# A change to a kernel

A Trainium2 kernel in Tile. Each change is traced through the code before it is run; then its result is given, and at the end why.

## The inputs

From the reference program:

~~~python
kernel_name = 'mk_adaln_attn_ffn_d1_seqx_r4_589c89'
~~~

The reference program's inputs, by name, type and shape:

~~~text
x: float32 [8, 512, 256]
fside_16xSxS_0: float32 [16, 512, 512]
cond_64: float32 [8, 64]
mask_BxS_bk0: bool [8, 512]
L0_cond_g_in: float32 [256]
L0_cond_null_attn_bias: float32 [16]
L0_cond_Wq: float32 [256, 1024]
L0_cond_Wkv: float32 [256, 128]
L0_cond_Wo: float32 [1024, 256]
L0_cond_g_out: float32 [256]
L0_attn_Wq: float32 [256, 256]
L0_attn_bq: float32 [256]
L0_attn_Wdown: float32 [256, 64]
L0_attn_bdown: float32 [64]
L0_attn_Wup: float32 [64, 512]
L0_attn_bup: float32 [512]
L0_attn_Wout: float32 [256, 256]
L0_attn_bout: float32 [256]
L0_cond2_wt: float32 [8, 256]
L0_cond2_wg: float32 [8, 64]
L0_cond2_w_gate: float32 [8, 256, 128]
L0_cond2_w_up: float32 [8, 256, 128]
L0_cond2_w_down: float32 [8, 128, 256]
L0_cond2_sw_gate: float32 [256, 256]
L0_cond2_sw_up: float32 [256, 256]
L0_cond2_sw_down: float32 [256, 256]
L0_ffn_in_proj_w: float32 [768, 256]
L0_ffn_in_proj_b: float32 [768]
L0_ffn_out_proj_w: float32 [256, 256]
L0_ffn_out_proj_b: float32 [256]
L0_ffn_ln1_g: float32 [256]
L0_ffn_ln1_b: float32 [256]
L0_ffn_ln2_g: float32 [256]
L0_ffn_ln2_b: float32 [256]
L0_ffn_w_group: float32 [256, 4]
L0_ffn_b_group: float32 [4]
L0_ffn_w_expert: float32 [4, 256, 2]
L0_ffn_b_expert: float32 [4, 2]
L0_ffn_w1: float32 [8, 256, 512]
L0_ffn_b1: float32 [8, 512]
L0_ffn_w2: float32 [8, 512, 256]
L0_ffn_b2: float32 [8, 256]
~~~

## The kernel

This version passes the check below. Parts that the changes do not touch are left out, as marked.

~~~python
from contextlib import ExitStack
from itertools import chain
import concourse.bass as bass
import concourse.tile as tile
from concourse import mybir
from concourse.masks import make_identity
from concourse._compat import with_exitstack
F32 = mybir.dt.float32
U8 = mybir.dt.uint8
I32 = mybir.dt.int32
AF = mybir.ActivationFunctionType
ALU = mybir.AluOpType
AX = mybir.AxisListType
PSUM = bass.MemoryType.PSUM
P = 128
B, S, D = 8, 512, 256
NT = S // P
KD = D // P
H = 16
DH = 64
HD = 16
E = 8
F = 512
EPS = 1e-5
MASKED = -1.0e30
TILE_BITS = 8
TILE = 1 << TILE_BITS
TILES = (B * S - E) // TILE + E
ROW = 2 * D + 16
GB = 2
TILE1_BITS = 7
TILE1 = 1 << TILE1_BITS
TILES1 = ((2 * GB * S - E) // TILE1 + E + 1) // 2 * 2
# ... lines 34 to 36 left out
def tile_adaln_attn_ffn(ctx: ExitStack, tc: tile.TileContext, a: dict, out: bass.AP):
    nc = tc.nc
    def bc(ap, axis, n):
        v = ap.unsqueeze(axis)
        shape = list(v.shape)
        shape[axis] = n
        return v.to_broadcast(shape)
# ... lines 44 to 48 left out
    def weave(main, side, n):
        for _ in main:
            for _ in range(n):
                next(side, None)
        for _ in side:
# ... lines 54 to 74 left out
        return mv, rs
    def rows_of(vec, n=P):
        return vec.partition_broadcast(n)
    def cols_of(vec):
        return vec.rearrange("(k p) -> p k", p=P)
    mid = ctx.enter_context(tc.tile_pool(name="mid", bufs=1, reuse_waits="tile"))
# ... lines 81 to 97 stand in the diff
    with nc.allow_non_contiguous_dma(reason="narrow rows"):
        nc.sync.dma_start(w_chosen, a["w_route"].rearrange("(k p) n -> p k n", p=P))
    br_bc = mid.tile([P, 12], F32, name="br_bc", tag="br_bc")
    nc.scalar.dma_start(br_bc, rows_of(a["b_route"]))
    before = mid.tile([P, P], F32, name="before", tag="before")
    nc.gpsimd.memset(before, 1.0)
    nc.gpsimd.affine_select(
        out=before, in_=before, pattern=[[1, P]], compare_op=ALU.is_gt, fill=0.0, base=0, channel_multiplier=-1
    )
    every = mid.tile([P, P], F32, name="every", tag="every")
    nc.gpsimd.memset(every, 1.0)
    token_id = mid.tile([P, B, NT], I32, name="token_id", tag="token_id")
    nc.gpsimd.iota(token_id, pattern=[[P, B * NT]], base=0, channel_multiplier=1)
    e_base = mid.tile([P, E], F32, name="e_base", tag="e_base")
# ... lines 112 to 121 stand in the diff
    nc.gpsimd.memset(sofar1, 0.0)
    tile_no = mid.tile([P, max(TILES, TILES1)], F32, name="tile_no", tag="tile_no")
    nc.gpsimd.iota(
        tile_no,
        pattern=[[1, max(TILES, TILES1)]],
        base=0,
        channel_multiplier=0,
        allow_small_or_imprecise_dtypes=True,
# ... lines 130 to 136 stand in the diff
        nc.tensor.matmul(bank, every, total, start=True, stop=True)
        count = small([P, E], "count")
        nc.vector.tensor_copy(count, bank)
        n_i = small([P, E], "n_i", I32)
        nc.vector.tensor_scalar(n_i, count, size - 1.0, None, ALU.add)
        nc.vector.tensor_scalar(n_i, n_i, bits, None, ALU.arith_shift_right)
        n_t = small([P, E], "n_t")
# ... lines 144 to 160 stand in the diff
        nc.vector.tensor_tensor(of_t, is_e, bc(first, 1, n), ALU.mult)
# ... lines 162 to 173 stand in the diff
        return t
    def oh_wload(name, src, cols):
        n = src.shape[0] // P
        return oh_load(name, [P, n, cols], src.rearrange("(k p) n -> p k n", p=P))
    OH_STEPS = 29
    oh_w = {}
    def load_oh():
        with nc.allow_non_contiguous_dma(reason="small vectors by partition"):
# ... lines 182 to 194 left out
        its = list(its)
# ... lines 196 to 204 left out
    oh_done = [0] * B
    def over_heads():
        while oh_todo:
            yield from one_over_heads(*oh_todo.pop(0))
    def one_over_heads(i, b, row=None):
        def bank(shape, name):
            return oh_ps[-1].tile(shape, F32, name=name, tag="m")
        if row is None:
            rows = slice(b * S + i * P, b * S + (i + 1) * P)
            cn = ohp.tile([P, D], F32, name="cn", tag="cn", bufs=2)
            nc.sync.dma_start(cn, cn_d[rows, :])
            xi = ohp.tile([P, D], F32, name="xi", tag="xi", bufs=2)
            nc.sync.dma_start(xi, a["x"][b, i * P : (i + 1) * P, :])
        else:
            cn = row
        yield
        pct = bank([P, KD, P], "pct")
        for k in range(KD):
            nc.tensor.transpose(pct[:, k, :], cn[:, k * P : (k + 1) * P], ident)
        cT = ohp.tile([P, KD, P], F32, name="cT", tag="cT")
# ... lines 225 to 227 left out
        qk = ohp.tile([P, 2, H, HD], F32, name="qk", tag="qk")
        pq = bank([P, D], "pq_h")
# ... lines 230 to 232 left out
        pl = bank([64, P], "pl")
        for k in range(KD):
            nc.tensor.matmul(pl, oh_w["awd"][:, k, :], cT[:, k, :], start=(k == 0), stop=(k == KD - 1))
        lat = ohp.tile([64, P], F32, name="lat", tag="lat")
# ... lines 237 to 250 left out
        at = ohp.tile([P, H, H], F32, name="at", tag="at")
        oh = ohp.tile([P, H, HD], F32, name="oh", tag="oh", bufs=2)
        def products(dst, of):
            prs = {}
            for c in range(11):
                if c < 8:
                    pr = prs[c] = ohp.tile([P, 2, 16, 16], F32, name="pr", tag="prod", bufs=4)
# ... lines 258 to 267 left out
        nc.scalar.activation(at, at, AF.Exp, scale=HD**-0.5)
# ... lines 269 to 279 left out
        ohT = ohp.tile([P, KD, P], F32, name="ohT", tag="ohT")
        nc.scalar.copy(ohT, poT)
        px = bank([P, D], "px")
        for k in range(KD):
            nc.tensor.matmul(px, ohT[:, k, :], oh_w["awout"][:, k, :], start=(k == 0), stop=(k == KD - 1))
        if row is not None:
            pin(nc.vector.tensor_tensor(row, px, oh_w["bout"], ALU.add))
# ... lines 287 to 289 left out
        xo = ohp.tile([P, D], F32, name="xo", tag="xo", bufs=1)
        pin(nc.vector.tensor_tensor(xo, px, xi, ALU.add))
        nc.sync.dma_start(rows_d[rows, 0:D], xo)
        r = b % GB * S + i * P
        nc.sync.dma_start(x1_d[b // GB][r : r + P, :], xo)
# ... lines 295 to 298 left out
    early_keys = aw.tile([1, B, LAST * P], U8, name="early_keys", tag="early_keys")
    nc.sync.dma_start(early_keys, a["mask"][:, 0 : LAST * P].unsqueeze(0))
    kept_i = aw.tile([1, 1], I32, name="kept", tag="kept")
    nc.vector.tensor_reduce(kept_i, early_keys, AX.XY, ALU.max)
# ... lines 303 to 309 left out
    with nc.allow_non_contiguous_dma(reason="small vectors by partition"):
# ... lines 311 to 323 left out
    for k in range(KD):
        for g in range(2):
            pr = ohp.tile([P, 8, DH], F32, name="wn_pr", tag="prod", bufs=4)
            nc.vector.tensor_tensor(
                pr,
                wq[:, k, g * 512 : (g + 1) * 512].rearrange("p (h d) -> p h d", h=8),
                bc(nk_bc, 1, 8),
                ALU.mult,
            )
            nc.vector.tensor_reduce(
                wn[:, k, g].rearrange("p j hh -> p hh j"),
                pr.rearrange("p (hh j) d -> p hh j d", j=2),
                AX.X,
                ALU.add,
            )
    def hand_over(i, b, pc, mv, rs):
        cn = ohp.tile([P, D], F32, name="cn_out", tag="cn", bufs=2)
        nc.vector.tensor_scalar(cn, pc, mv[:, 0, 0:1], rs[:, 0:1], ALU.subtract, ALU.mult)
        nc.sync.dma_start(cn_d[b * S + i * P : b * S + (i + 1) * P, :], cn)
# ... lines 343 to 348 stand in the diff
            bp_ = ph.enter_context(tc.tile_pool(name="a_bias", bufs=5, reuse_waits="tile"))
            wk = ph.enter_context(tc.tile_pool(name="a_wk", bufs=2, reuse_waits="tile"))
            ps_s = ph.enter_context(tc.tile_pool(name="a_ps_s", bufs=2, space=PSUM))
            ps_t = ph.enter_context(tc.tile_pool(name="a_ps_t", bufs=2, space=PSUM))
            ps_o = ph.enter_context(tc.tile_pool(name="a_ps_o", bufs=2, space=PSUM))
            ps_m = ph.enter_context(tc.tile_pool(name="a_ps_m", bufs=2, space=PSUM))
            oh_ps.append(ps_m)
            def wtile(shape, name):
                return wp.tile(shape, F32, name=name, tag=name)
# ... lines 358 to 364 left out
            steps = [(i, bp) for i in range(NT) for bp in range(B // 2)]
# ... lines 366 to 369 left out
            nc.vector.tensor_reduce(sel_j, sela.rearrange("p (h c) -> p c h", h=4), AX.X, ALU.max)
            sel_h = wtile([8, 4], "sel_h")
            nc.vector.tensor_reduce(sel_h, sela.rearrange("p (h c) -> p h c", h=4), AX.X, ALU.max)
            kT = [kvp.tile([65, S], F32, name=f"kT{b}", tag=f"kT{b}") for b in range(B)]
            vs = [kvp.tile([P, NT, DH], F32, name=f"v{b}", tag=f"v{b}") for b in range(B)]
            for b in range(B):
                m8 = ohp.tile([65, S], U8, name="m8", tag="prod", bufs=4)
# ... lines 377 to 387 left out
            def cut_bias(i, gjs):
                for g, j in gjs:
                    d = bias[i, g, j][:, :, i * P :]
                    nc.gpsimd.affine_select(
                        out=d,
                        in_=d,
                        pattern=[[0, 4], [-1, P]],
                        compare_op=ALU.is_ge,
                        fill=MASKED,
                        base=0,
                        channel_multiplier=1,
                    )
            ready = {}
            def prepare(n):
                i, bp = steps[n]
                xp = x_pairs.pop(n)
# ... lines 404 to 406 left out
                for t in range(2):
                    nc.vector.tensor_scalar(
                        xh[:, t, :], xp[:, t, :], mv[:, t, 0:1], rs[:, t : t + 1], ALU.subtract, ALU.mult
# ... lines 410 to 415 left out
                xT = wk.tile([P, KD, 2 * P], F32, name="xT", tag="xT")
# ... lines 417 to 455 left out
            def queries(n, g):
                xT = ready[n][0]
# ... lines 458 to 476 left out
            def open_unit(x):
                n, g, bl = units[x]
# ... lines 479 to 483 left out
            def score(x, j, h):
                n, g, bl = units[x]
# ... lines 486 to 525 left out
            def apply(x, kt):
                n, g, bl = units[x]
# ... lines 528 to 540 left out
            def normalize(x):
                n, g, bl = units[x]
# ... lines 543 to 560 left out
            def divide(x):
                n, g, bl = units[x]
                f = state.pop(x)
                if g == 0:
                    oTs[n, bl] = wk.tile([P, 8, P], F32, name="oT", tag="oT", bufs=3)
# ... lines 566 to 568 left out
            def finish(x):
                n, g, bl = units[x]
# ... lines 571 to 604 left out
            def chores(x):
                n, g, bl = units[x]
                i, bp = steps[n]
                u = 2 * g + bl
                one, k = [], 0
# ... lines 610 to 624 left out
                two = iter(())
                if u == 0:
                    if n + 2 < len(steps):
                        load_x(n + 2)
                    two = queries(n, 1)
                    k += 2
                    if n + 1 < len(steps):
                        two = chain(two, prepare(n + 1))
                        k += 5
                elif u == 1 and n + 1 < len(steps):
                    two = queries(n + 1, 0)
# ... lines 636 to 643 left out
            for x, (n, g, bl) in enumerate(units):
                n_t = 2 * (steps[n][0] + 1)
# ... lines 646 to 687 left out
    def late_keys():
        with ExitStack() as ph:
            wp = ph.enter_context(tc.tile_pool(name="l_w", bufs=1, reuse_waits="tile"))
# ... lines 691 to 694 left out
            ps_m = ph.enter_context(tc.tile_pool(name="l_ps_m", bufs=2, space=PSUM))
            oh_ps.append(ps_m)
            tail = slice(LAST * P, S)
            PAIRS = B // 2
# ... lines 699 to 708 left out
            for g in range(2):
                for j in range(2):
                    nc.sync.dma_start(bias[:, g, j], bias_v[g, j, tail, :, tail])
                    nc.gpsimd.affine_select(
                        out=bias[:, g, j],
                        in_=bias[:, g, j],
                        pattern=[[0, 4], [-1, P]],
                        compare_op=ALU.is_ge,
                        fill=MASKED,
                        base=0,
                        channel_multiplier=1,
# ... lines 720 to 723 left out
            qTs = [
                [[wp.tile([65, 4, 2 * P], F32, name=f"qT{u}{g}{j}", tag=f"qT{u}{g}{j}") for j in range(2)] for g in range(2)]
# ... lines 726 to 733 left out
            pn = ps_m.tile([P, D], F32, name="pn", tag="m")
# ... lines 735 to 739 left out
            row = wp.tile([P, D], F32, name="row", tag="row")
# ... lines 741 to 758 left out
            def prepare(bp):
# ... lines 760 to 770 left out
                xT = wk.tile([P, KD, 2 * P], F32, name="xT", tag="xT")
# ... lines 772 to 832 left out
            def score(x, j):
                bp, g, bl = units[x]
# ... lines 835 to 871 left out
            def quotients(x):
                f = state[x]
                rc = f["rc"]
                nc.vector.tensor_tensor(rc, f["ngm"], f["ns"], ALU.subtract)
# ... lines 876 to 878 left out
                for j in range(2):
                    nc.vector.tensor_tensor(f[j], f[j], bc(rc[:, j, :], 2, P), ALU.mult)
# ... lines 881 to 887 left out
            def apply(x):
                bp, g, bl = units[x]
                f = state.pop(x)
                po = ps_o.tile([P, 4 * P], F32, name="po", tag="o")
                for j in range(2):
                    nc.tensor.matmul(
                        po[j * DH : (j + 1) * DH, :], vs[:, 2 * bp + bl, :], f["pT", j], start=True, stop=True
                    )
                if g == 0:
                    oTs[bp, bl] = wk.tile([P, 8, P], F32, name="oT", tag="oT")
                nc.scalar.copy(oTs[bp, bl][:, 4 * g : 4 * g + 4, :].rearrange("p h q -> p (h q)"), po)
            def finish(x):
                bp, g, bl = units[x]
                if g == 0:
                    return
                oT = oTs.pop((bp, bl))
                pc = ps_m.tile([P, D], F32, name="pc", tag="m")
# ... lines 905 to 908 left out
                hand_over(LAST, 2 * bp + bl, pc, mv, rs)
            side = over_heads_here()
            prep = chain.from_iterable(prepare(bp) for bp in range(PAIRS))
            for _ in range(9):
                next(prep)
            def aside(n):
                for _ in range(n):
# ... lines 916 to 921 stand in the diff
                    aside(2)
                    if 0 < x <= n:
                        turn(x - 1, j)
                    aside(2)
                    if x % 4 < 3:
                        for _ in range((2, 2, 1)[x % 4] if j else (2, 1, 1)[x % 4]):
# ... lines 928 to 936 left out
            for _ in over_heads():
                pass
    kept = nc.values_load(kept_i, min_val=0, max_val=1)
    with tc.If(kept != 0) as arms:
        any_keys()
    assert not oh_todo and sum(oh_done) == NT * B - (B - BESIDE)
    oh_done[:] = [0] * B
    with arms.Else():
        late_keys()
    assert not oh_todo and sum(oh_done) == NT * B - (B - BESIDE)
    shared.close()
    oh_ps.clear()
    oh_todo += [(LAST, b) for b in range(BESIDE, B)]
    def transposed(pool, ps, src, tag, bufs=1, ps_tag="t"):
        dst = pool.tile([P, KD, S], F32, name=tag, tag=tag, bufs=bufs)
        for k in range(KD):
            pt = ps.tile([P, NT, P], F32, name="pt_" + tag, tag=ps_tag)
            for t in range(NT):
                nc.tensor.transpose(pt[:, t, :], src[:, t, k * P : (k + 1) * P], ident)
            copy(k, dst[:, k, :], pt.rearrange("p t q -> p (t q)"))
        return dst
    def first_max(pool, src, rank, tag, oh):
        p, n, w = src.shape
        m = pool.tile([p, n], F32, name="fm_m" + tag, tag="fm_m" + tag)
        nc.vector.tensor_reduce(m, src, AX.X, ALU.max)
        nc.vector.tensor_tensor(oh, src, bc(m, 2, w), ALU.is_equal)
        nc.vector.tensor_tensor(oh, oh, bc(rank, 1, n), ALU.mult)
        r = pool.tile([p, n], F32, name="fm_r" + tag, tag="fm_r" + tag)
        nc.vector.tensor_reduce(r, oh, AX.X, ALU.max)
        nc.vector.tensor_tensor(oh, oh, bc(r, 2, w), ALU.is_equal)
        return m
    def choose(wk, ps, tag, xT):
        pl = ps.tile([P, NT, 12], F32, name="pl_g", tag=tag)
        for t in range(NT):
            for k in range(KD):
                nc.tensor.matmul(
                    pl[:, t, :], xT[:, k, t * P : (t + 1) * P], w_chosen[:, k, :], start=(k == 0), stop=(k == KD - 1)
                )
        gl = wk.tile([P, NT, 4], F32, name="gl", tag="gl", bufs=1)
        nc.vector.tensor_tensor(gl, pl[:, :, 0:4], bc(br_bc[:, 0:4], 1, NT), ALU.add)
        el = wk.tile([P, NT * 4, 2], F32, name="el", tag="el", bufs=1)
        nc.vector.tensor_tensor(
            el.rearrange("p (t g) e -> p t (g e)", t=NT), pl[:, :, 4:12], bc(br_bc[:, 4:12], 1, NT), ALU.add
# ... lines 980 to 1000 left out
    def alone(dma, key, why):
        tc.declare_no_dep(dma.ins, group=key, reason=why)
        tc.add_to_no_dep_group(key, dma.ins)
    def hand_on_to(wk, ps, tag, b, xr):
        xT = transposed(wk, ps, xr[:, :, 0:D], "x2T", ps_tag=tag)
# ... lines 1006 to 1011 left out
        for t in range(NT):
            nc.vector.tensor_tensor(sofar[:, t + 1, :], sofar[:, t, :], oe[:, t, :], ALU.add)
        pr = ps.tile([P, NT, E], F32, name="pr_r", tag=tag)
        nc.tensor.matmul(pr, before, oe, start=True, stop=False)
        nc.tensor.matmul(pr, every, sofar[:, 0:NT, :], start=False, stop=True)
        place = wk.tile([P, NT, E], F32, name="place", tag="place", bufs=1)
        nc.vector.tensor_tensor(place, pr, bc(e_base, 1, NT), ALU.add)
        nc.vector.tensor_tensor(place, place, oe, ALU.mult)
        pf = wk.tile([P, NT], F32, name="pf", tag="pf", bufs=1)
        nc.vector.tensor_reduce(pf, place, AX.X, ALU.add)
        pi = wk.tile([P, NT], I32, name="pi", tag="pi")
        nc.vector.tensor_copy(pi, pf)
        nc.vector.tensor_copy(sofar[:, 0, :], sofar[:, NT, :])
        for t in range(NT):
            sc = nc.gpsimd.indirect_dma_start(
                out=ids_d,
                out_offset=bass.IndirectOffsetOnAxis(ap=pi[:, t : t + 1], axis=0),
                in_=token_id[:, b, t : t + 1],
                in_offset=None,
                bounds_check=E * B * S - 1,
                oob_is_err=False,
            )
            alone(sc, "ids", "no two tokens have one place")
        yield
    with ExitStack() as ph:
        wp = ph.enter_context(tc.tile_pool(name="b_w", bufs=1, reuse_waits="tile"))
        wk = ph.enter_context(tc.tile_pool(name="b_wk", bufs=2, reuse_waits="tile"))
        ps_s = ph.enter_context(tc.tile_pool(name="b_ps_s", bufs=2, space=PSUM))
        ps_o = ph.enter_context(tc.tile_pool(name="b_ps_o", bufs=1, space=PSUM))
        ps_m = ph.enter_context(tc.tile_pool(name="b_ps_m", bufs=3, space=PSUM))
        def load(name, shape, src, eng=None):
            t = wp.tile(shape, F32, name=name, tag=name)
# ... lines 1044 to 1048 left out
        with nc.allow_non_contiguous_dma(reason="small vectors by partition"):
            wtT = wload("wtT", a["wtT"], E)
            wgT = load("wgT", [64, E], a["wgT"], nc.scalar)
            gT = load("gT", [64, B], a["condT"], nc.scalar)
# ... lines 1053 to 1059 left out
        wv = wp.tile([P, KD, H, HD], F32, name="wv", tag="wv")
        bv_bc = wp.tile([P, H, HD], F32, name="bv_bc", tag="bv_bc")
        with nc.allow_non_contiguous_dma(reason="values without their padding"):
# ... lines 1063 to 1068 left out
            )
        wop = wload("wop", a["wo_pad"], D)
        VW = HD + 1
        v_sets = [wp.tile([P, NT, H * VW + 32 - VW], F32, name=f"v{u}", tag=f"v{u}") for u in range(3)]
        for t_ in v_sets:
            nc.gpsimd.memset(t_, 1.0)
# ... lines 1075 to 1089 stand in the diff
            gb = wk.tile([64, P], F32, name="gb", tag="gb", bufs=1)
            nc.vector.tensor_copy(gb, gT[:, b : b + 1].to_broadcast([64, P]))
            pl = ps_m.tile([P, NT, E], F32, name="pl_r", tag="m")
            for t in range(NT):
                for k in range(KD):
                    nc.tensor.matmul(
                        pl[:, t, :], xT[:, k, t * P : (t + 1) * P], wtT[:, k, :], start=(k == 0), stop=False
# ... lines 1097 to 1099 left out
            nc.vector.tensor_reduce(m, pl, AX.X, ALU.max)
            sc = wk.tile([P, NT, E], F32, name="r_sc", tag="r_sc")
            nc.vector.tensor_tensor(sc, pl, bc(m, 2, E), ALU.subtract)
            nc.scalar.activation(sc, sc, AF.Exp, scale=0.5)
            nc.vector.tensor_reduce(m, sc, AX.X, ALU.add)
# ... lines 1105 to 1114 stand in the diff
            m2 = first_max(wk, s2, rank8, "2", oc[:, 1])
            den = wk.tile([P, NT], F32, name="r_den", tag="r_den")
            nc.vector.tensor_tensor(den, m1, m2, ALU.add)
            nc.vector.tensor_scalar(den, den, 1e-20, None, ALU.add)
            nc.vector.reciprocal(den, den)
            nc.vector.tensor_tensor(mw[:, 0], m1, den, ALU.mult)
            nc.vector.tensor_tensor(mw[:, 1], m2, den, ALU.mult)
            both_e = wk.tile([P, NT, E], F32, name="r_o", tag="r_o")
            nc.vector.tensor_tensor(both_e, oc[:, 0], oc[:, 1], ALU.add)
            yield
            sf = sofar1[:, q]
            for t in range(NT):
                nc.vector.tensor_tensor(sf[:, t + 1, :], sf[:, t, :], both_e[:, t, :], ALU.add)
# ... lines 1128 to 1197 stand in the diff
                    for u in range(2):
# ... lines 1199 to 1205 stand in the diff
                    for c in range(2):
                        for k in range(KD):
                            nc.tensor.matmul(
                                pg[:, c, u, :], w[:, u, c, k, :], xT[:, k, u, :], start=(k == 0), stop=(k == KD - 1)
                            )
                hh = hs[j] = wk.tile([P, 2, P], F32, name="hh1", tag="hh1")
                nc.scalar.mul(hh, pg[:, 0], 0.01)
# ... lines 1213 to 1219 stand in the diff
                    nc.tensor.matmul(py[:, u, :], hh[:, u, :], wd[:, u, :], start=True, stop=True)
                y1 = wk.tile([P, 2, D], F32, name="y1", tag="y1")
# ... lines 1222 to 1246 stand in the diff
            narrow(PAIRS - 1)
            yield
        def gated(xT, wg_, wu_):
            pg = ps_m.tile([P, S], F32, name="pg", tag="m")
            for k in range(KD):
                nc.tensor.matmul(pg, wg_[:, k, :], xT[:, k, :], start=(k == 0), stop=(k == KD - 1))
# ... lines 1253 to 1256 left out
            pu = ps_m.tile([P, S], F32, name="pu", tag="m")
            for k in range(KD):
                nc.tensor.matmul(pu, wu_[:, k, :], xT[:, k, :], start=(k == 0), stop=(k == KD - 1))
# ... lines 1260 to 1262 left out
        kone = wp.tile([P, 1], F32, name="kone", tag="kone")
        nc.vector.tensor_reduce(
            kone, selb.rearrange("p (h r) -> p h r", h=4)[:, :, 0], AX.X, ALU.add
        )
        nc.vector.tensor_tensor(bkp, bkp, kone.to_broadcast([P, 4]), ALU.add)
        nmz = [wp.tile([P, NT, P], F32, name=f"nmz{u}", tag=f"nmz{u}") for u in range(2)]
        for t_ in nmz:
            nc.gpsimd.memset(t_, 0.0)
        def hand_on(b, xr):
            yield from hand_on_to(wk, ps_m, "m", b, xr)
        x1, x1Ts = {}, {}
        def load_x1(b):
            x1[b] = wk.tile([P, NT, D], F32, name="x1", tag="x1", bufs=1)
            r = b % GB * S
            assert oh_done[b] == NT
# ... lines 1278 to 1295 stand in the diff
                hc = yield from gated(xT, swg[:, :, c * P : (c + 1) * P], swu[:, :, c * P : (c + 1) * P])
                hs.append(hc)
            yg = {}
            for u in range(2):
                pd = ps_m.tile([P, 2, D], F32, name="pd", tag="m")
# ... lines 1301 to 1308 left out
            for t in range(NT + 2):
                if t < NT:
                    yg[t] = wk.tile([P, 2, D], F32, name="yg", tag="yg", bufs=3)
                    for c in range(2):
                        nc.gpsimd.indirect_dma_start(
                            out=yg[t][:, c, :],
                            out_offset=None,
                            in_=y1_d[grp],
                            in_offset=bass.IndirectOffsetOnAxis(ap=yi[:, c, t : t + 1], axis=0),
                            bounds_check=TILES1 * TILE1 - 1,
                            oob_is_err=False,
                        )
                if t > 1:
                    for c in range(2):
                        yt = y[:, t - 2, :]
                        pin(
                            nc.vector.scalar_tensor_tensor(
                                yt, yg[t - 2][:, c, :], mw[:, c, t - 2 : t - 1], yt, ALU.mult, ALU.add
# ... lines 1327 to 1330 left out
        def project(n):
# ... lines 1332 to 1334 left out
            pq = ps_m.tile([P, S], F32, name="pq_s", tag="m")
# ... lines 1336 to 1340 left out
            pk = ps_m.tile([P, S], F32, name="pk_s", tag="m")
            for k in range(KD):
                nc.tensor.matmul(pk, wkp[:, k, gs], yT[:, k, :], start=(k == 0), stop=(k == KD - 1))
            kk = ks[n] = wk.tile([P, S], F32, name="k_s", tag="k_s", bufs=3)
            nc.scalar.activation(kk, pk, AF.Identity, bias=bkp[:, g : g + 1])
            yield
# ... lines 1347 to 1353 stand in the diff
            yield
            for u in range(2):
                pv = ps_m.tile([P, 2, D], F32, name="pv_s", tag="m")
                for t in range(2):
                    q = (2 * u + t) * P
# ... lines 1359 to 1372 left out
        def heads(pr):
            return [slice(hd * 32, hd * 32 + 32) for hd in (2 * pr, 2 * pr + 1)]
        def greatest(n, t, pr):
            pss = ps_s.tile([P, 2, S], F32, name="pss", tag="s")
            for u, r in enumerate(heads(pr)):
# ... lines 1378 to 1380 left out
            return lambda: nc.vector.tensor_reduce(
                nmz[n % 2].rearrange("p t (h r) -> p t h r", h=4)[:, t, 2 * pr : 2 * pr + 2, HD],
                pss,
                AX.X,
# ... lines 1385 to 1387 left out
        def augment(n):
            pm = ps_m.tile([P, NT, P], F32, name="pm", tag="m")
# ... lines 1390 to 1393 left out
        def weigh(n, c, pr):
            pst = ps_s.tile([P, 2, S], F32, name="pst", tag="s")
            for u, r in enumerate(heads(pr)):
# ... lines 1397 to 1399 left out
            pT = weights[n, c, pr] = wk.tile([P, 2, S], F32, name="pT_s", tag="pT_s", bufs=3)
            return lambda: nc.scalar.activation(pT, pst, AF.Exp)
        def both(m, t, n, c, pr):
            after = []
            if m < 4 * B:
                after.append(greatest(m, t, pr))
            if n >= 0:
                after.append(weigh(n, c, 1 - pr))
# ... lines 1408 to 1410 left out
        def gather(n, c):
# ... lines 1412 to 1414 left out
            ws = [weights.pop((n, c, pr)) for pr in range(2)]
# ... lines 1416 to 1424 left out
        for t_ in ones_over:
            nc.gpsimd.memset(t_, 0.0)
        def divide(n):
# ... lines 1428 to 1431 left out
            row = lambda t: t.rearrange("(h r) q -> h r q", h=4)[:, HD]
# ... lines 1433 to 1478 left out
        for _ in chain(route(0), route(1), mixture(0), begin(0), project(0), project(1)):
# ... lines 1480 to 1484 left out
        for j in range(8 + LEAD):
            n, i, pr = half(j)
# ... lines 1487 to 1492 left out
        for q in range(B // GB):
            plan.append((64 * q + 16, begin(2 * q + 1), BEGIN))
            if q + 1 < B // GB:
                plan += [(None, route(GB * q + GB + u), ROUTE) for u in range(GB)]
                plan.append((None, mixture(q + 1), MIX))
                plan.append((64 * q + 48, begin(2 * q + 2), BEGIN))
        side, goals, total = [], [], 0
        for by, it, n in plan:
            side.append(it)
            total += n
            if by is not None:
                goals.append((by, total))
# ... lines 1505 to 1507 left out
        for j in range(halves):
            n, i, pr = half(j)
# ... lines 1510 to 1513 left out
            assert pm == pr
            both(m, t, n, i, pr)
            for _ in range(3 + j % 2):
                next(late, None)
            if j % 8 == 8 - LEAD and n + 1 < 4 * B:
                augment(n + 1)
            if j % 8 in (1, 2):
                if j % 8 == 1:
                    after = project(n + 2) if n + 2 < 4 * B else iter(())
# ... lines 1523 to 1528 left out
            while done < due - 1e-6:
                assert next(side, "end") != "end"
                done += 1
            if pr == 0 and i:
# ... lines 1533 to 1537 left out
        assert done == total and next(side, "end") == "end"
        for _ in chain(over, end(B - 1)):
            pass
    with ExitStack() as ph:
        wp = ph.enter_context(tc.tile_pool(name="c_w", bufs=1, reuse_waits="tile"))
        wk = ph.enter_context(tc.tile_pool(name="c_wk", bufs=2, reuse_waits="tile"))
# ... lines 1544 to 1546 left out
        b1c = wp.tile([P, E, 4], F32, name="b1c", tag="b1c")
        with nc.allow_non_contiguous_dma(reason="small vectors by partition"):
            nc.scalar.dma_start(b1c, a["b1"].rearrange("e (c p) -> p e c", p=P))
        g2_bc = wp.tile([P, D], F32, name="g2_bc", tag="g2_bc")
        nc.scalar.dma_start(g2_bc, rows_of(a["ln2_g"]))
        b2_bc = wp.tile([P, D], F32, name="b2_bc", tag="b2_bc")
        nc.scalar.dma_start(b2_bc, rows_of(a["ln2_b"]))
        def small(shape, name, dtype=F32):
            return wp.tile(shape, dtype, name=name, tag=name)
        xgs = [small([P, TILE // P, ROW], f"xg{u}") for u in range(4)]
# ... lines 1557 to 1563 stand in the diff
        def fetch(j):
            e = nc.sync.value_load(steer[0:1, 0, j : j + 1], min_val=0, max_val=E - 1)
            r0 = nc.sync.value_load(steer[0:1, 1, j : j + 1], min_val=0, max_val=places - TILE)
            ids = wk.tile([P, U], I32, name="ids_j", tag="ids_j", bufs=6)
            with nc.allow_non_contiguous_dma(reason="a number for each row"):
                nc.sync.dma_start(ids, ids_d[bass.ds(r0, TILE), :].rearrange("(u p) o -> p (u o)", p=P))
            xg = xgs[j % len(xgs)]
            for u in range(U):
                nc.gpsimd.indirect_dma_start(
                    out=xg[:, u, :],
                    out_offset=None,
                    in_=rows_d,
                    in_offset=bass.IndirectOffsetOnAxis(ap=ids[:, u : u + 1], axis=0),
                    bounds_check=B * S - 1,
                    oob_is_err=False,
                )
            w1 = wk.tile([P, KD, F], F32, name="w1", tag="w1", bufs=3)
            nc.sync.dma_start(w1, a["w1"][bass.ds(e, 1)].rearrange("e (k p) f -> p (e k) f", p=P))
            w2 = wk.tile([P, 4, D], F32, name="w2", tag="w2", bufs=3)
            nc.sync.dma_start(w2, a["w2"][bass.ds(e, 1)].rearrange("e (c p) d -> p (e c) d", p=P))
            b2 = wk.tile([P, D], F32, name="b2", tag="b2", bufs=3)
            nc.sync.dma_start(b2, a["b2"][bass.ds(e, 1), :].rearrange("e d -> (e d)").partition_broadcast(P))
            bsel = wk.tile([P, 4, E], F32, name="bsel", tag="bsel", bufs=3)
            nc.vector.tensor_tensor(
                bsel, b1c.rearrange("p e c -> p c e"), bc(is_e[:, j, :], 1, 4), ALU.mult
            )
            b1 = wk.tile([P, 4], F32, name="b1", tag="b1", bufs=3)
            nc.vector.tensor_reduce(b1, bsel, AX.X, ALU.add)
            tiles[j] = ids, xg, w1, w2, b2, b1
        xTs, hs = {}, {}
        def turn(j):
            xg = tiles[j][1]
            xT = xTs[j] = wk.tile([P, KD, TILE], F32, name="xTj", tag="xTj", bufs=2)
            pt = ps_t.tile([P, KD, U, P], F32, name="pt_j", tag="t")
            for k in range(KD):
                for u in range(U):
                    nc.tensor.transpose(pt[:, k, u, :], xg[:, u, D + k * P : D + (k + 1) * P], ident)
            copy(j, xT.rearrange("p k q -> p (k q)"), pt.rearrange("p k u q -> p (k u q)"))
        def widen(j):
            _, _, w1, _, _, b1 = tiles[j]
            xT = xTs.pop(j)
            h = hs[j] = wk.tile([P, 4, TILE], F32, name="h_e", tag="h_e", bufs=3)
            for c in range(4):
                ph_ = ps_h.tile([P, TILE], F32, name="ph", tag="h")
                for k in range(KD):
                    nc.tensor.matmul(
                        ph_, w1[:, k, c * P : (c + 1) * P], xT[:, k, :], start=(k == 0), stop=(k == KD - 1)
# ... lines 1611 to 1615 left out
        def close(j):
            ids, xg, _, w2, b2, _ = tiles.pop(j)
            h = hs.pop(j)
            py = ps_y.tile([P, U, D], F32, name="py", tag="y")
# ... lines 1620 to 1638 left out
            for u in range(U):
                sc = nc.gpsimd.indirect_dma_start(
                    out=out_f,
                    out_offset=bass.IndirectOffsetOnAxis(ap=ids[:, u : u + 1], axis=0),
                    in_=z[:, u, :],
                    in_offset=None,
                    bounds_check=B * S - 1,
                    oob_is_err=False,
# ... lines 1647 to 1660 left out
def _arrays(i):
# ... lines 1662 to 1731 left out
    sel = np.zeros((2, 4, 4, 2, DH), f32)
# ... lines 1733 to 1754 left out
~~~

## The check

Each version is built for the chip and then run in the instruction-level simulator with its race detector on. The run must end, and the outputs must be finite and agree with the reference within bounds. A version can fail by a data race, a semaphore race, a deadlock, NaN or inf, wrong values, a read of memory that it has not written, or a refusal by the build. The simulator fills memory that was never written with NaN and refuses most reads of bytes that still belong to an earlier tile. Tile gives a tile its slot at its first write; tiles of one tag take their slots in the order in which the code first writes them, while other ready work may be reordered; a deadlock over slots is found when the kernel is built. The race detector takes semaphore waits and drains, with what follows from them, as order. Queue order serves between TensorE's matmuls and transposes, except in the row-tile case below; on another engine it does not order a compute instruction's write after an earlier compute instruction's read, whatever the distance. It also counts as data races, when nothing orders them, two engines on one PSUM bank and 32-partition quadrant, reads included; two matmuls from different row tiles of one tiling mode into one bank and quadrant; and two Pool instructions in which different Q7 cores both read or both write the same 16 partitions, the cores being counted from each operand's start partition. A wait on an engine's compute instruction covers its earlier compute instructions. Most reads of SBUF or PSUM bytes last written under another tensor's name are refused, padding included.

## Change 1, to the kernel above

~~~diff
--- before.py
+++ after.py
@@ -81,17 +81,10 @@
     dram = ctx.enter_context(tc.tile_pool(name="dram", bufs=1, space=bass.MemoryType.DRAM))
     places = E * B * S + TILES * TILE
     ids_d = dram.tile([places, 1], I32, name="ids", tag="ids")
-    none = mid.tile([P, places // P], I32, name="none", tag="none")
-    nc.gpsimd.memset(none, B * S)
-    nc.sync.dma_start(ids_d.rearrange("(p n) o -> p (n o)", p=P), none)
     rows_d = dram.tile([B * S, ROW], F32, name="rows", tag="rows")
-    places1 = E * GB * S + TILES1 * TILE1
-    assert places1 % P == 0
-    ids1_d, x1_d, y1_d = [], [], []
+    xs_d = dram.tile([TILES1 * TILE1, D], F32, name="xs", tag="xs")
+    x1_d, y1_d = [], []
     for q in range(B // GB):
-        t = dram.tile([places1, 1], I32, name=f"ids1{q}", tag=f"ids1{q}")
-        nc.sync.dma_start(t.rearrange("(p n) o -> p (n o)", p=P), none[:, 0 : places1 // P])
-        ids1_d.append(t)
         x1_d.append(dram.tile([GB * S, D], F32, name=f"x1_{q}", tag=f"x1_{q}"))
         y1_d.append(dram.tile([TILES1 * TILE1, D], F32, name=f"y1_{q}", tag=f"y1_{q}"))
     w_chosen = mid.tile([P, KD, 12], F32, name="wr", tag="wr")
@@ -112,10 +105,6 @@
     nc.gpsimd.iota(
         e_base, pattern=[[B * S, E]], base=0, channel_multiplier=0, allow_small_or_imprecise_dtypes=True
     )
-    e_base1 = mid.tile([P, E], F32, name="e_base1", tag="e_base1")
-    nc.gpsimd.iota(
-        e_base1, pattern=[[GB * S, E]], base=0, channel_multiplier=0, allow_small_or_imprecise_dtypes=True
-    )
     sofar = mid.tile([P, NT + 1, E], F32, name="sofar", tag="sofar")
     nc.gpsimd.memset(sofar, 0.0)
     sofar1 = mid.tile([P, B // GB, NT + 1, E], F32, name="sofar1", tag="sofar1")
@@ -130,7 +119,7 @@
     )
     e_no = mid.tile([P, E], F32, name="e_no", tag="e_no")
     nc.gpsimd.iota(e_no, pattern=[[1, E]], base=0, channel_multiplier=0, allow_small_or_imprecise_dtypes=True)
-    def table(pool, bank, total, base, n, bits, name):
+    def table(pool, bank, total, n, bits, name, base=None):
         def small(shape, what, dtype=F32):
             return pool.tile(shape, dtype, name=name + what, tag=name + what, bufs=1)
         size = float(1 << bits)
@@ -144,17 +133,21 @@
         nc.vector.tensor_copy(n_t, n_i)
         end_t = small([P, E], "end_t")
         nc.vector.tensor_tensor_scan(end_t, every[:, 0:E], n_t, 0.0, ALU.mult, ALU.add)
+        lead = small([P, E], "lead")
+        nc.vector.tensor_tensor(lead, end_t, n_t, ALU.subtract)
+        nc.vector.tensor_scalar(lead, lead, size, None, ALU.mult)
         past = small([P, n, E], "past")
         no = tile_no[:, 0:n]
         nc.vector.tensor_tensor(past, bc(end_t, 1, n), bc(no, 2, E), ALU.is_le)
         t_e = small([P, n], "t_e")
         nc.vector.tensor_reduce(t_e, past, AX.X, ALU.add)
         nc.vector.tensor_scalar(t_e, t_e, float(E - 1), None, ALU.min)
+        steer = small([P, 2, n], "steer", I32)
+        nc.vector.tensor_copy(steer[:, 0, :], t_e)
+        if base is None:
+            return steer, None, lead
         is_e = past
         nc.vector.tensor_tensor(is_e, bc(e_no, 1, n), bc(t_e, 2, E), ALU.is_equal)
-        lead = small([P, E], "lead")
-        nc.vector.tensor_tensor(lead, end_t, n_t, ALU.subtract)
-        nc.vector.tensor_scalar(lead, lead, size, None, ALU.mult)
         first = small([P, E], "first")
         nc.vector.tensor_tensor(first, base, lead, ALU.subtract)
         of_t = small([P, n, E], "of_t")
@@ -162,12 +155,17 @@
         t_start = small([P, n], "t_start")
         nc.vector.tensor_reduce(t_start, of_t, AX.X, ALU.add)
         nc.vector.scalar_tensor_tensor(t_start, no, size, t_start, ALU.mult, ALU.add)
-        steer = small([P, 2, n], "steer", I32)
-        nc.vector.tensor_copy(steer[:, 0, :], t_e)
         nc.vector.tensor_copy(steer[:, 1, :], t_start)
-        return steer, is_e, first
+        return steer, is_e, lead
     ohp = ctx.enter_context(tc.tile_pool(name="oh", bufs=1, reuse_waits="tile"))
     cn_d = dram.tile([B * S, D], F32, name="cn", tag="cn")
+    none = ohp.tile([P, places // P], I32, name="none", tag="prod", bufs=4)
+    nc.gpsimd.memset(none, B * S)
+    nc.sync.dma_start(ids_d.rearrange("(p n) o -> p (n o)", p=P), none)
+    def fill():
+        zero = ohp.tile([P, 2 * D], F32, name="zero", tag="prod", bufs=4)
+        nc.gpsimd.memset(zero, 0.0)
+        nc.scalar.dma_start(xs_d.rearrange("(n p u) c -> p n (u c)", p=P, u=2), bc(zero, 1, TILES1 // 2))
     def oh_load(name, shape, src, eng=None):
         t = ohp.tile(shape, F32, name=name, tag=name)
         (eng or nc.sync).dma_start(t, src)
@@ -343,6 +341,7 @@
         if i < LAST or b < BESIDE:
             oh_todo.append((i, b))
     def any_keys():
+        fill()
         with ExitStack() as ph:
             wp = ph.enter_context(tc.tile_pool(name="a_w", bufs=1, reuse_waits="tile"))
             kvp = ph.enter_context(tc.tile_pool(name="a_kv", bufs=1, reuse_waits="tile"))
@@ -916,6 +915,8 @@
                     next(side, None)
             n = len(units)
             for x in range(n + 3):
+                if x == n // 2:
+                    fill()
                 for j in range(2):
                     if x < n:
                         score(x, j)
@@ -1075,15 +1076,13 @@
         bo_bc = load("bo_bc", [P, D], rows_of(a["bo"]), nc.scalar)
         g1_bc = load("g1_bc", [P, D], rows_of(a["ln1_g"]), nc.scalar)
         b1_bc = load("b1_bc", [P, D], rows_of(a["ln1_b"]), nc.scalar)
-        def alone_id(dma, q):
-            alone(dma, f"ids1{q}", "no two tokens have one place")
-        sel = {}
+        chosen, ranks, slots, sel = {}, {}, {}, {}
         def route(b):
             q, bl = divmod(b, GB)
             if b not in x1:
                 load_x1(b)
             yield
-            xT = x1Ts[b] = transposed(wk, ps_m, x1.pop(b), "x1T", bufs=2, ps_tag="m")
+            xT = x1Ts[b] = transposed(wk, ps_m, x1[b], "x1T", bufs=2, ps_tag="m")
             yield
             if (b + 1) % GB:
                 load_x1(b + 1)
@@ -1105,10 +1104,11 @@
             nc.vector.reciprocal(m, m)
             nc.vector.tensor_tensor(sc, sc, bc(m, 2, E), ALU.mult)
             yield
-            oc = wp.tile([P, 2, NT, E], F32, name=f"oc{b}", tag=f"oc{b}")
-            mw = wp.tile([P, 2, NT], F32, name=f"mw{b}", tag=f"mw{b}")
-            pf = wp.tile([P, 2, NT], F32, name=f"pf{b}", tag=f"pf{b}")
-            sel[b] = oc, mw, pf
+            if bl == 0:
+                chosen[q] = wp.tile([P, GB, 2, NT, E], F32, name="oc", tag="oc", bufs=2)
+                ranks[q] = wp.tile([P, GB, NT, E], F32, name="rk", tag="rk", bufs=2)
+            oc = chosen[q][:, bl]
+            mw = sel[b] = wp.tile([P, 2, NT], F32, name=f"mw{b}", tag=f"mw{b}")
             m1 = first_max(wk, sc, rank8, "1", oc[:, 0])
             s2 = wk.tile([P, NT, E], F32, name="r_s2", tag="r_s2")
             nc.vector.scalar_tensor_tensor(s2, oc[:, 0], -2.0, sc, ALU.mult, ALU.add)
@@ -1128,70 +1128,61 @@
             pr = ps_m.tile([P, NT, E], F32, name="pr_1", tag="m")
             nc.tensor.matmul(pr, before, both_e, start=True, stop=False)
             nc.tensor.matmul(pr, every, sf[:, 0:NT, :], start=False, stop=True)
-            place = wk.tile([P, NT, E], F32, name="place1", tag="place1")
-            nc.vector.tensor_tensor(place, pr, bc(e_base1, 1, NT), ALU.add)
-            at = wk.tile([P, 2, NT, E], F32, name="place2", tag="place2")
-            nc.vector.tensor_tensor(at, oc, bc(place, 1, 2), ALU.mult)
-            nc.vector.tensor_reduce(pf.rearrange("p c t -> p (c t)"), at.rearrange("p c t e -> p (c t) e"), AX.X, ALU.add)
-            pi = wk.tile([P, 2, NT], I32, name="pi1", tag="pi1")
-            nc.vector.tensor_copy(pi, pf)
+            nc.vector.tensor_copy(ranks[q][:, bl], pr)
             nc.vector.tensor_copy(sf[:, 0, :], sf[:, NT, :])
-            for c in range(2):
-                for t in range(NT):
-                    sc_ = nc.gpsimd.indirect_dma_start(
-                        out=ids1_d[q],
-                        out_offset=bass.IndirectOffsetOnAxis(ap=pi[:, c, t : t + 1], axis=0),
-                        in_=token_id[:, bl, t : t + 1],
-                        in_offset=None,
-                        bounds_check=E * GB * S - 1,
-                        oob_is_err=False,
-                    )
-                    alone_id(sc_, q)
-            yield
-        xg1 = [wp.tile([P, 2, D], F32, name=f"xg1{u}", tag=f"xg1{u}") for u in range(3)]
-        for t_ in xg1:
-            nc.gpsimd.memset(t_, 0.0)
-        shift = {}
+            yield
         PAIRS = TILES1 // 2
-        WAIT = 4
+        WAIT = 5
         def mixture(q):
             bank = ps_m.tile([P, E], F32, name="pn1", tag="m")
-            steer, _, first = table(wp, bank, sofar1[:, q, 0, :], e_base1, TILES1, TILE1_BITS, "m_")
-            shift[q] = wp.tile([P, E], F32, name="shift", tag="shift", bufs=2)
-            nc.vector.tensor_scalar(shift[q], first, -1.0, None, ALU.mult)
-            yield
-            yield
+            steer, _, lead = table(wp, bank, sofar1[:, q, 0, :], TILES1, TILE1_BITS, "m_")
+            rk, oc = ranks.pop(q), chosen.pop(q)
+            nc.vector.tensor_tensor(
+                rk.rearrange("p b t e -> p (b t) e"), rk.rearrange("p b t e -> p (b t) e"), bc(lead, 1, GB * NT), ALU.add
+            )
+            nc.vector.tensor_tensor(
+                oc.rearrange("p b c t e -> p b c (t e)"),
+                oc.rearrange("p b c t e -> p b c (t e)"),
+                bc(rk.rearrange("p b t e -> p b (t e)"), 2, 2),
+                ALU.mult,
+            )
+            sf_ = wk.tile([P, GB * 2 * NT], F32, name="slot_f", tag="slot_f", bufs=1)
+            nc.vector.tensor_reduce(sf_, oc.rearrange("p b c t e -> p (b c t) e"), AX.X, ALU.add)
+            slot = slots[q] = wp.tile([P, GB, 2, NT], I32, name="slot", tag="slot", bufs=2)
+            nc.vector.tensor_copy(slot.rearrange("p b c t -> p (b c t)"), sf_)
             got, xTs, hs = {}, {}, {}
+            def scatter(bl):
+                xb = x1.pop(GB * q + bl)
+                for c in range(2):
+                    for t in range(NT):
+                        sc_ = nc.gpsimd.indirect_dma_start(
+                            out=xs_d,
+                            out_offset=bass.IndirectOffsetOnAxis(ap=slot[:, bl, c, t : t + 1], axis=0),
+                            in_=xb[:, t, :],
+                            in_offset=None,
+                            bounds_check=TILES1 * TILE1 - 1,
+                            oob_is_err=False,
+                        )
+                        alone(sc_, f"xs{q}", "no two tokens have one place")
             def fetch(j):
-                ids_j = []
                 w = wk.tile([P, 2, 2, KD, P], F32, name="w_gu", tag="w_gu")
                 wd = wk.tile([P, 2, D], F32, name="w_dn", tag="w_dn", bufs=3)
                 for u in range(2):
                     i = 2 * j + u
                     e = nc.sync.value_load(steer[0:1, 0, i : i + 1], min_val=0, max_val=E - 1)
-                    r0 = nc.sync.value_load(steer[0:1, 1, i : i + 1], min_val=0, max_val=places1 - TILE1)
-                    ids = wk.tile([P, 1], I32, name="ids1_j", tag="ids1_j", bufs=8)
-                    with nc.allow_non_contiguous_dma(reason="a number for each row"):
-                        nc.sync.dma_start(ids, ids1_d[q][bass.ds(r0, TILE1), :])
-                    ids_j.append(ids)
                     for c, src in enumerate(("w_gate", "w_up")):
                         nc.sync.dma_start(
                             w[:, u, c], a[src][bass.ds(e, 1)].rearrange("e (k p) m -> p (e k) m", p=P)
                         )
                     nc.sync.dma_start(wd[:, u], a["w_down"][bass.ds(e, 1)].rearrange("e m d -> (e m) d"))
-                got[j] = ids_j, w, wd
+                got[j] = w, wd
+            rows_of_pair = {}
             def rows(j):
-                for u in range(2):
-                    nc.gpsimd.indirect_dma_start(
-                        out=xg1[j % len(xg1)][:, u, :],
-                        out_offset=None,
-                        in_=x1_d[q],
-                        in_offset=bass.IndirectOffsetOnAxis(ap=got[j][0][u], axis=0),
-                        bounds_check=GB * S - 1,
-                        oob_is_err=False,
-                    )
+                xg = rows_of_pair[j] = wk.tile([P, 2, D], F32, name="xg1", tag="xg1")
+                r = 2 * j * TILE1
+                nc.sync.dma_start(xg, xs_d[r : r + 2 * TILE1, :].rearrange("(u p) c -> p u c", p=P))
             def turn(j):
-                xg = xg1[j % len(xg1)]
+                xg = rows_of_pair.pop(j)
                 xT = xTs[j] = wk.tile([P, KD, 2, P], F32, name="xT1", tag="xT1")
                 pt = ps_m.tile([P, KD, 2, P], F32, name="pt_1", tag="m")
                 for k in range(KD):
@@ -1199,7 +1190,7 @@
                         nc.tensor.transpose(pt[:, k, u, :], xg[:, u, k * P : (k + 1) * P], ident)
                 nc.scalar.copy(xT.rearrange("p k u q -> p (k u q)"), pt.rearrange("p k u q -> p (k u q)"))
             def widen(j):
-                w = got[j][1]
+                w = got[j][0]
                 xT = xTs.pop(j)
                 pg = ps_m.tile([P, 2, 2, P], F32, name="pg1", tag="m")
                 for u in range(2):
@@ -1213,7 +1204,7 @@
                 pin(nc.vector.tensor_tensor(hh, hh, pg[:, 0], ALU.max))
                 pin(nc.vector.tensor_tensor(hh, hh, pg[:, 1], ALU.mult))
             def narrow(j):
-                wd = got.pop(j)[2]
+                wd = got.pop(j)[1]
                 hh = hs.pop(j)
                 py = ps_m.tile([P, 2, D], F32, name="py1", tag="m")
                 for u in range(2):
@@ -1222,25 +1213,27 @@
                 nc.scalar.copy(y1, py)
                 r = 2 * j * TILE1
                 nc.scalar.dma_start(y1_d[q][r : r + 2 * TILE1, :].rearrange("(u p) c -> p u c", p=P), y1)
+            scatter(0)
             fetch(0)
             yield
+            scatter(1)
+            fetch(1)
+            for _ in range(WAIT - 1):
+                yield
             rows(0)
-            fetch(1)
-            yield
             rows(1)
-            for _ in range(WAIT - 2):
-                yield
+            yield
+            yield
             turn(0)
             yield
             for j in range(PAIRS):
                 widen(j)
                 if j + 2 < PAIRS:
+                    rows(j + 2)
                     fetch(j + 2)
                 yield
                 if j:
                     narrow(j - 1)
-                if j + 2 < PAIRS:
-                    rows(j + 2)
                 if j + 1 < PAIRS:
                     turn(j + 1)
                 yield
@@ -1278,18 +1271,7 @@
             nc.sync.dma_start(x1[b], x1_d[b // GB][r : r + S, :].rearrange("(t p) c -> p t c", p=P))
         def experts(b, y):
             grp = b // GB
-            oc, mw, pf = sel.pop(b)
-            at = wk.tile([P, 2, NT, E], F32, name="place2", tag="place2")
-            nc.vector.tensor_tensor(
-                at.rearrange("p c t e -> p (c t) e"),
-                oc.rearrange("p c t e -> p (c t) e"),
-                bc(shift[grp], 1, 2 * NT),
-                ALU.mult,
-            )
-            yp = wk.tile([P, 2 * NT], F32, name="yp", tag="yp")
-            nc.vector.tensor_reduce(yp, at.rearrange("p c t e -> p (c t) e"), AX.X, ALU.add)
-            yi = wk.tile([P, 2, NT], I32, name="yi", tag="yi")
-            nc.vector.tensor_tensor(yi.rearrange("p c t -> p (c t)"), yp, pf.rearrange("p c t -> p (c t)"), ALU.add)
+            mw, yi = sel.pop(b), slots[grp][:, b % GB]
             xT = x1Ts.pop(b)
             hs = []
             for c in range(2):
@@ -1347,7 +1329,7 @@
         def begin(b):
             y = ys[b] = wk.tile([P, NT, D], F32, name="y", tag="y", bufs=3)
             yield from experts(b, y)
-            if b + 1 < B:
+            if b + 1 < B and (b + 1) % GB == 0:
                 load_x1(b + 1)
             yT = yTs[b] = transposed(wk, ps_m, y, "yT", bufs=2, ps_tag="m")
             nc.gpsimd.tensor_tensor(y, y, bc(bo_bc, 1, NT), ALU.add)
@@ -1557,7 +1539,7 @@
         for t in xgs:
             nc.gpsimd.memset(t, 0.0)
         pn = ps_t.tile([P, E], F32, name="pn", tag="t")
-        steer, is_e, _ = table(wp, pn, sofar[:, 0, :], e_base, TILES, TILE_BITS, "")
+        steer, is_e, _ = table(wp, pn, sofar[:, 0, :], TILES, TILE_BITS, "", e_base)
         U = TILE // P
         out_f = out.rearrange("b s c -> (b s) c")
         tiles = {}
~~~

### Trace

1. Hunks in order.
- 81: drops `none` from `mid` and the `ids1_d` tables; adds DRAM `xs_d` [TILES1*TILE1, D].
- 112: drops `e_base1`.
- 130 to 162: `table` takes an optional `base`, computes `lead` earlier, writes `steer[:, 0]` earlier, returns `lead`.
- 162: `none` moves to `ohp`, tag `prod`, bufs=4; new `fill()` (tile `zero`, tag `prod`, DMA into `xs_d`).
- 343, 916: `fill()` is called once in each arm of `tc.If`.
- 1075: `x1[b]` is read in `route` without `pop`.
- 1105: `oc`, `rk` become per-group tiles, bufs=2.
- 1128 to 1222: slots are computed in `mixture`; `scatter` writes rows into `xs_d`; `rows` is a plain load into tag `xg1`; `WAIT` 4 to 5; yields rearranged.
- 1278: `experts` takes `yi` from `slots`.
- 1347: `begin` calls `load_x1` only at a group boundary.
- 1557: new argument order for `table`.

2. Constants. TILES1 = ((2048 − 8)//128 + 8 + 1)//2*2 = 24, PAIRS = 12, `xs_d` has 3072 rows. TILES = 4088//256 + 8 = 23, places = 32768 + 5888 = 38656, `none` is [128, 302] int32 = 1208 B. `zero` is 2048 B, equal to `wn_pr` [8, 64] fp32 and `pr` [2, 16, 16] fp32 in tag `prod`. The tag does not grow.

3. Tag `x1`. The unchanged line is `x1[b] = wk.tile([P, NT, D], F32, name="x1", tag="x1", bufs=1)`: one slot. In the passing code `route` does `x1.pop(b)` into `transposed`, so the transposes are the last readers and the slot is free before `load_x1(b + 1)`. After the change the last readers of `x1[b]` are the eight indirect DMAs of `scatter(bl)`: `xb = x1.pop(GB * q + bl)`, `in_=xb[:, t, :]`. Can two tiles of this tag be live together?

4. The opening chain, `chain(route(0), route(1), mixture(0), begin(0), ...)`, by hand.
- `route(0)`: 0 not in `x1`, so `load_x1(0)` writes x1[0] and takes the slot. Transposes read it. `(0 + 1) % 2 = 1`, so `load_x1(1)` is traced: a `nc.sync.dma_start` into a second tile of tag `x1`.
- That DMA is the first write of x1[1]. It needs the only slot, which is released when every accessor of x1[0] is done, `scatter(0)` among them.
- `route(1)`: 1 is in `x1`; `transposed(..., x1[1], ...)` needs the load. From its `xT` come `pl`, `sc`, `chosen[0][:, 1]`, `both_e`, `sf`, `ranks[0][:, 1]`.
- `mixture(0)`: `table(wp, bank, sofar1[:, q, 0, :], ...)` reads the total that `route(1)` wrote with `nc.vector.tensor_copy(sf[:, 0, :], sf[:, NT, :])`. The adds and products on `rk` and `oc` cover both `bl`. One copy writes the whole of `slot`.
- `scatter(0)` uses `slot[:, 0, c, t : t + 1]` as offset and reads x1[0].

The chain: load of x1[1] waits for release of x1[0]; release waits for `scatter(0)`; `scatter(0)` waits for `slot`; `slot` waits for `lead` and for `route(1)`; `route(1)` waits for the load of x1[1]. Every link is a data dependency or the single slot, so no reordering opens it. The diff does not touch the `bufs=1` line, and no printed line copies x1[0] elsewhere. The cycle is closed on every schedule.

5. Could an earlier refusal come at trace time? `assert done == total` depends on `ROUTE`, `MIX`, `BEGIN`.
- `route`: old tail has one `yield`, new tail has one.
- `mixture` before the pair loop, old: 2 after the table, 1 after `fetch(0)`, 1 after `fetch(1)`, WAIT − 2 = 2, 1 after `turn(0)`: 7 = WAIT + 3 with WAIT = 4.
- New: 1 after `fetch(0)`, WAIT − 1 = 4, 2 after `rows(1)`, 1 after `turn(0)`: 8 = WAIT + 3 with WAIT = 5.
- The loop keeps two yields a pair. The definition of `MIX` is left out; the counts agree if it is written in `WAIT`, and the change of `WAIT` keeps the same offset of 3. No refusal follows from the printed lines.

6. Dictionary keys. `x1`: group 0 pops 0 and 1 in `scatter`. `begin(0)`: (0 + 1) % 2 = 1, no load. `begin(1)`: 2 % 2 = 0, `load_x1(2)`; `route(2)` finds it and loads 3; `mixture(1)` pops 2 and 3. `begin(7)`: 8 < 8 false. `slots[grp]` is set in `mixture(grp)` before `begin(2*grp)`. `sel[b]` is now `mw` alone and is unpacked so. No missing key. Group 1 repeats the cycle of step 4 with x1[2] and x1[3], and so do groups 2 and 3.

7. `table`. With `base=None` only `steer[:, 0, :]` is written, and the new `fetch` reads only `steer[0:1, 0, i : i + 1]`; the `r0` load is gone. In phase c, `e_base` arrives as `base`, `first = base − lead`, both halves are written. The values there are unchanged.

8. Slot values. slot = lead[e] + rank, rank below count[e] and so below n_t[e]·128. The largest end is at most 2040//128 + 8 = 23 tiles, inside 24, under `bounds_check` 3071. Old `yi` = pf − first = (base + rank) − (base − lead) = rank + lead: the same number. `oc` is overwritten in place after `route` finished with it, and `experts` no longer reads it.

9. `fill()`. The destination view is [128, 12, 512]: n = 3072/(128·2) = 12 = TILES1 // 2, each element named once. The source repeats with step 0; the Trainium skill, DMA: Bandwidth & Descriptors, allows a repeating source and forbids only a repeating destination. Each arm calls it once (`x == n // 2` lies in `range(n + 3)`), so all rows of `xs_d` are written before `rows(j)` reads padding. `zero` is memset under its own name before the DMA reads it.

10. `xs_d` reuse. Scatters of group q are freed from one another by key `xs{q}` only; the `rows` loads of group q − 1 are outside that group and keep their tracked order before the next scatters. Within a group the slots are distinct, as rank differs per token and expert and a token's two experts differ.

11. Other tags. `xg1` has the pool's 2 slots: xg(0), xg(1) written, `turn(0)` frees the first, `rows(2)` comes at j = 0, `turn(1)` at j = 0, `rows(3)` at j = 1, last `rows(11)` at j = 9 after `turn(9)` at j = 8. `slot` bufs=2: slots[q + 1] is written while at most slots[q] is read. `oc`, `rk` die in `mixture`. Space in phase b shrinks: `xg1` 6 KiB to 4 KiB, `x1` still one slot. None of these blocks.

12. Weighing. The one fault is the cycle of step 4: two live tiles of tag `x1` with `bufs=1`, the first held until a scatter that depends on the second. It is certain and lies in the first group. The unseen `MIX` is the only earlier risk, and the counts speak against it. The forecast is a deadlock over the `x1` slot, reported when the kernel is built.

Verdict before the run: it deadlocks (chance of passing: 3 in 100).

### Result

The version deadlocked.

~~~text
DeadlockException: Deadlock detected!
Tile x1_13368 (needed by I-13369, InstDMACopy from kernel.py::1271) is waiting for a slot of tag 'x1' (without tag= or offset=, a tile's tag is its name) of pool 'b_wk' (bufs=1); all of that tag's slots are held by x1_13353.
Tile cn_15052 (needed by I-15053, InstDMACopy from kernel.py::213) is waiting for a slot of tag 'cn' (without tag= or offset=, a tile's tag is its name) of pool 'oh' (bufs=2); all of that tag's slots are held by cn_14394, cn_14684.
Tile xi_15054 (needed by I-15055, InstDMACopy from kernel.py::215) is waiting for a slot of tag 'xi' (without tag= or offset=, a tile's tag is its name) of pool 'oh' (bufs=2); all of that tag's slots are held by xi_14396, xi_14686.
Tile gb_14806 (needed by I-14807, InstTensorCopy from kernel.py::1090) is waiting for a slot of tag 'gb' (without tag= or offset=, a tile's tag is its name) of pool 'b_wk' (bufs=1); all of that tag's slots are held by gb_13442.
If the tiles on a line above must be live at the same time, raise bufs= for their tag or give some of them another tag.
  line 1733, in kernel: with _tile.TileContext(nc) as tc:
~~~

## Trying a fix

Step 4 found this fault. In the message, `x1_13368`, needed by the DMA at line 1271, is x1[1]; `x1_13353` is x1[0], which holds the only `b_wk` slot (bufs=1) until `scatter(0)`. The cn, xi and gb lines are likely followers. A second slot is required.

~~~diff
--- before.py
+++ after.py
@@ -1266,5 +1266,5 @@
         x1, x1Ts = {}, {}
         def load_x1(b):
-            x1[b] = wk.tile([P, NT, D], F32, name="x1", tag="x1", bufs=1)
+            x1[b] = wk.tile([P, NT, D], F32, name="x1", tag="x1", bufs=2)
             r = b % GB * S
             assert oh_done[b] == NT
~~~

Both tiles of a group now fit until their scatters. x1[2] is first written in `begin(1)`, after `mixture(0)` has traced both scatters, and x1[3] follows in `route(2)`, so two slots suffice in every group. The slot adds 4096 bytes per partition; `xg1` gives back 2048, and `none`, the per-sequence `oc` and `pf` and the place tiles give back more. The remaining risk is a fault in the new `xs_d` path that the deadlock hid. Chance of passing: 87 in 100.

The patched version passed the check.

The run confirms that two `x1` slots build and that the `xs_d` path, which the deadlock hid, passes this check; the patched version was not run on a chip. The patch cures the fault, adds no order and keeps the whole change. It gives up 4096 bytes per partition of `b_wk`. The run does not show which given-back tiles make room for them. The patch leaves the tags `cn`, `xi` and `gb` as they were and the version builds, so their lines in the message only followed from the `x1` slot. No other printed tag needs the same mending.

## Why change 1 failed

The rule that decides the case comes from the check's description and from the closing advice of the message: a tile takes its slot at its first write, and tiles of one tag that must be live together need as many `bufs`. The `bufs=1` line also stands in the kernel before the change. There the transposes in `route` were the last readers, so the slot came free without anything from `route(1)`.

On a chip. The build stops while the instructions are being ordered, so no program exists and nothing reaches a chip.

The trace in hindsight. Step 4 decided it, and the run bears it out. Step 5 rested on the left-out definition of `MIX`, and on `ROUTE` and `BEGIN`; the patched version changes only `bufs`, so `assert done == total` holds and that doubt is settled. The same pass agrees with steps 7 to 11 under this check: `table`, the slot values, `fill()`, the reuse of `xs_d` and tag `xg1`; it tests none of them alone. Step 6's claim that groups 1 to 3 repeat the cycle follows from the code but was not shown by a run, since the build stopped earlier.

To carry over. When a change moves a tile's last reader later, count the tiles of that tag that are live together against `bufs`, and check whether the new reader depends on data from the next tile of the same tag.
